# Rescheduled preamble (scale search, adjacency loads, hi/lo splits) and an in-place, stage-batched layer-norm tail on g_sb with regrouped waits

A Trainium2 kernel in raw Bass, reviewed for correctness before it was run.

## The reference

~~~python
import numpy as np
import jax
import jax.numpy as jnp
def _softmax(x, axis=-1):
    return jax.nn.softmax(x, axis=axis)
def _gelu(x):
    return jax.nn.gelu(x, approximate=True)
def _silu(x):
    return jax.nn.silu(x)
def _sigmoid(x):
    return jax.nn.sigmoid(x)
def _layernorm(x, axis=-1, eps=1e-05):
    m = jnp.mean(x, axis=axis, keepdims=True)
    v = jnp.var(x, axis=axis, keepdims=True)
    return (x - m) / jnp.sqrt(v + eps)
def _scatter_add(tgt, idx, src, axis=0):
    return tgt.at[idx].add(src)
def _segment_sum(src, seg, n):
    return jax.ops.segment_sum(src, seg, n)
kernel_name = 'mk_adj_resnorm_d1_adj_r2_177c25'
def setup_inputs(seed: int=0):
    np.random.seed(seed)
    _w = jnp.asarray
    def _rec_inputs():
        import jax
        import jax.numpy as jnp
        _gk = jax.random.key(seed)
        x = -0.0002928 + 1 * jax.random.normal(jax.random.fold_in(_gk, 1), (4096, 256), jnp.float32)
        _a = jax.random.bernoulli(jax.random.fold_in(_gk, 2), 0.000976562, (4096, 4096))
        _a = jnp.logical_or(_a, jnp.eye(4096, dtype=bool))
        _af = _a.astype(jnp.float32)
        adj = _af
        return (x, adj)
    x, adj = _rec_inputs()
    def _L0_gnn_setup():
        import jax, jax.numpy as jnp
        import numpy as np
        N = 4096
        F_IN = 256
        F_OUT = 256
        DENSITY = 0.01
        key = jax.random.key(seed)
        k_x, k_adj, k_w, k_b = jax.random.split(key, 4)
        input_features = jax.random.normal(k_x, (N, F_IN), dtype=jnp.float32)
        adj = (jax.random.uniform(k_adj, (N, N)) < DENSITY).astype(jnp.float32)
        idx = jnp.arange(N)
        adj = adj.at[idx, idx].set(1.0)
        W = jax.random.normal(k_w, (F_IN, F_OUT), dtype=jnp.float32) / np.sqrt(F_IN)
        b = jax.random.normal(k_b, (F_OUT,), dtype=jnp.float32) * 0.01
        return {'input_features': input_features, 'adj': adj, 'W': W, 'b': b}
    _L0_gnn_all = _L0_gnn_setup()
    _L0_gnn_in = {k: v for k, v in _L0_gnn_all.items() if k in ('W', 'b')}
    del _L0_gnn_all
    return {'x': x, 'adj': adj, 'L0_gnn_W': _L0_gnn_in['W'], 'L0_gnn_b': _L0_gnn_in['b']}
def reference(x, adj, L0_gnn_W, L0_gnn_b):
    import jax
    import jax.numpy as jnp
    def _L0_gnn_ref(input_features, adj, W, b):
        import jax, jax.numpy as jnp
        import numpy as np
        N = 4096
        F_IN = 256
        F_OUT = 256
        DENSITY = 0.01
        A = (adj != 0).astype(input_features.dtype)
        hidden = input_features @ W + b
        deg = jnp.sum(A, axis=0)
        return A @ hidden / deg[:, None]
    x = _layernorm(x + _L0_gnn_ref(x, adj, L0_gnn_W, L0_gnn_b), axis=-1)
    return x
_drawn_inputs = setup_inputs
def setup_inputs(seed=0):
    import zlib
    import numpy as np
    out = dict(_drawn_inputs(seed))
    spreads = {}
    factors = {'L0_gnn_b': 5.607}
    for name, (base, spread) in spreads.items():
        noise = np.random.default_rng([zlib.crc32(name.encode()), seed]).standard_normal(out[name].shape)
        drawn = base * np.exp(spread * noise) if base else spread * noise
        out[name] = jnp.asarray(drawn.astype(out[name].dtype))
    for name, factor in factors.items():
        out[name] = (out[name] * factor).astype(out[name].dtype)
    return out
~~~

## The kernel before

This version passed the check below.

~~~python
from contextlib import ExitStack
import concourse.bass as bass
from concourse import mybir
P = 128
QUADS = 4
QP = P // QUADS
WORD = 4
MARK = 4
STAGE = 4
RING = 8
BANKS = 4
X_CHUNKS = (1, 3, 4)
TURN, SPREAD, SPLIT = 4, 5, 6
MASK_AT, TURN_AT = 12, 13
EPS = 1e-5
F32, F16, F8 = mybir.dt.float32, mybir.dt.float16, mybir.dt.float8e5
U8, U16, U32 = mybir.dt.uint8, mybir.dt.uint16, mybir.dt.uint32
ALU, ACT, AX = mybir.AluOpType, mybir.ActivationFunctionType, mybir.AxisListType
def build(nc, x, adj, w, b, out):
    N, F = x.shape
    T = N // P
    GROUPS = T // WORD
    QC = N // QUADS
    KC = F // P
    PAIRS = T // 2
    X_FROM = [sum(X_CHUNKS[:c]) for c in range(len(X_CHUNKS) + 1)]
    PRELOAD = RING
    assert T % RING == 0 and RING % STAGE == 0 and RING % BANKS == 0 and F == 256 and T * MARK < 256
    assert QC == GROUPS * QP * WORD and STAGE == WORD
    split_after, k = [[] for _ in range(PAIRS + 1)], 0
    for u in range(SPLIT, PAIRS):
        while k <= u - 1 and len(split_after[u]) < 2:
            split_after[u].append(k)
            k += 1
    split_after[PAIRS] = list(range(k, PAIRS))
    x_v = x.rearrange("(q m a e) f -> q a m (e f)", q=QUADS, m=GROUPS, a=QP, e=WORD)
    out_v = out.rearrange("(q m a e) f -> m q a (e f)", q=QUADS, m=GROUPS, a=QP, e=WORD)
    adj_v = adj.rearrange("(r m a e) (q c) -> m e q a r c", r=QUADS, m=GROUPS, a=QP, e=WORD, q=QUADS)
    w_v = w.rearrange("(c p) f -> p c f", c=KC)
    with ExitStack() as ctx:
        def sb(name, shape, dt):
            return ctx.enter_context(nc.sbuf_tensor(name, shape, dt))
        def sem(name):
            return ctx.enter_context(nc.semaphore(name))
        agg = ctx.enter_context(nc.psum_tensor("agg", [P, BANKS, 2 * F], F32))
        xT_ps = ctx.enter_context(nc.psum_tensor("xT_ps", [P, 2, 2 * KC, P], F32))
        h_ps = ctx.enter_context(nc.psum_tensor("h_ps", [P, 2, 2, F], F32))
        x_sb = sb("x_sb", [P, T, F], F32)
        g_sb = sb("g_sb", [P, T, F], F32)
        parts = sb("parts", [P, T, 2 * F], F16)
        adj_f = sb("adj_f", [P, STAGE, QUADS, QC], F32)
        mask8 = sb("mask8", [P, QUADS, QC], U8)
        maskT = sb("maskT", [P, RING, GROUPS, P], U32)
        hilo = sb("hilo", [P, 2, 2 * F], F32)
        deg_acc = sb("deg_acc", [P, GROUPS, P], U32)
        stats = sb("stats", [P, WORD, 6], F32)
        mv = sb("mv", [P, 2, WORD, 2], F32)
        std = sb("std", [P, 2, WORD], F32)
        rstd = sb("rstd", [P, 2, WORD], F32)
        shift = sb("shift", [P, 2, WORD], F32)
        rdeg4 = sb("rdeg4", [P, T], F32)
        newton = sb("newton", [P, 2, WORD], F32)
        deg4 = sb("deg4", [P, T], F32)
        inv_deg = sb("inv_deg", [P, T], F32)
        x_max = sb("x_max", [P, GROUPS], F32)
        col = sb("col", [P, 12], F32)
        early = maskT[:, RING - 2:RING].rearrange("p r m n -> p (r m n)").bitcast(F32)
        w_sb = early[:, 0:KC * F].rearrange("p (c f) -> p c f", c=KC)
        b_sb = early[:, 512:512 + F]
        ident = early[:, 768:768 + P]
        ones = early[:, 896:896 + P]
        xT_sb = early[:, 1024:2048].rearrange("p (k j n) -> p k j n", k=2, j=2 * KC)
        y_sb = adj_f[:, 0].rearrange("p g c -> p (g c)")[:, 0:2 * WORD * F].rearrange(
            "p (k e f) -> p k e f", k=2, e=WORD)
        part_max, all_max, both_max = col[:, 0:2], col[:, 2:4], col[:, 4:6]
        b_max, lead, scale, unscale, eps = (col[:, i:i + 1] for i in range(6, 11))
        max_rows, max_cols = agg[0:1, 2, 0:2 * P].rearrange("p (k n) -> p k n", k=2), agg[:, 3, 0:2]
        w_landed = sem("w_landed")
        x_landed = [sem(f"x_landed{c}") for c in range(len(X_CHUNKS))]
        adj_landed = [sem(f"adj_landed{s}") for s in range(STAGE)]
        ident_zero, ident_ready = sem("ident_zero"), sem("ident_ready")
        zeros_ready = sem("zeros_ready")
        xT_ready, xT_copied = sem("xT_ready"), sem("xT_copied")
        h_ready, h_biased, x_maxed = sem("h_ready"), sem("h_biased"), sem("x_maxed")
        max_step, max_turned, max_spread = sem("max_step"), sem("max_turned"), sem("max_spread")
        scale_ready = sem("scale_ready")
        hi_ready, lo_ready = sem("hi_ready"), sem("lo_ready")
        mask_made, maskT_ready, deg_added = sem("mask_made"), sem("maskT_ready"), sem("deg_added")
        agg_full, agg_copied, g_ready = sem("agg_full"), sem("agg_copied"), sem("g_ready")
        deg_step = sem("deg_step")
        hi_added = sem("hi_added")
        y_ready, stats_ready, mv_ready = sem("y_ready"), sem("stats_ready"), sem("mv_ready")
        std_ready, newton_step, shift_ready = sem("std_ready"), sem("newton_step"), sem("shift_ready")
        out_ready, out_stored = sem("out_ready"), sem("out_stored")
        def load_adj(queue, m, e, quads):
            for q in quads:
                queue.dma_start(adj_f[q * QP:(q + 1) * QP, e], adj_v[m, e, q]).then_inc(adj_landed[e], 16)
        def load_x(queue, c, quads):
            for q in quads:
                queue.dma_start(x_sb[q * QP:(q + 1) * QP, X_FROM[c] * WORD:X_FROM[c + 1] * WORD, :],
                                x_v[q, :, X_FROM[c]:X_FROM[c + 1]]).then_inc(x_landed[c], 16)
        def x_chunk_of(group):
            return max(c for c in range(len(X_CHUNKS)) if X_FROM[c] <= group)
        block = ctx.enter_context(nc.Block())
        @block.sync
        def _(sp):
            load_x(sp, 0, (0, 1))
            sp.dma_start(w_sb, w_v).then_inc(w_landed, 16)
            for c in range(1, len(X_CHUNKS)):
                load_x(sp, c, (0, 1))
            for e in range(STAGE):
                load_adj(sp, 0, e, (0, 1))
            with sp.Fori(1, GROUPS) as m:
                for e in range(WORD):
                    sp.wait_ge(mask_made, WORD * m + (e - STAGE + 1))
                    load_adj(sp, m, e, (0, 1))
            with sp.Fori(0, GROUPS) as m:
                sp.wait_ge(out_ready, WORD * m + WORD)
                for q in range(QUADS):
                    sp.dma_start(out_v[m, q], g_sb[q * QP:(q + 1) * QP, bass.ts(m, WORD), :]).then_inc(out_stored, 16)
            sp.wait_ge(out_stored, 16 * QUADS * GROUPS)
        @block.gpsimd
        def _(pool):
            nc.gpsimd.memset(ident, 0.0).then_inc(ident_zero, 1)
            pool.wait_ge(ident_zero, 1)
            nc.gpsimd.affine_select(out=ident, in_=ident, compare_op=ALU.not_equal, fill=1.0, base=0,
                                    pattern=[[-1, P]], channel_multiplier=1).then_inc(ident_ready, 1)
            with pool.Fori(0, (T - WORD) // 2) as i:
                for j in range(2):
                    pool.wait_ge(agg_copied, 2 * i + (j + 1))
                    nc.gpsimd.tensor_tensor(g_sb[:, bass.ds(2 * i + j, 1), :], hilo[:, j:j + 1, 0:F], hilo[:, j:j + 1, F:2 * F],
                                            ALU.add).then_inc(g_ready, 1)
        @block.scalar
        def _(act):
            load_x(act, 0, (2, 3))
            act.dma_start(b_sb, b.rearrange("(a f) -> a f", a=1).broadcast_to([P, F])).then_inc(w_landed, 16)
            for c in range(1, len(X_CHUNKS)):
                load_x(act, c, (2, 3))
            def split_hi(u):
                act.wait_ge(h_biased, u + 1)
                nc.scalar.activation(parts[:, 2 * u:2 * u + 2, 0:F], g_sb[:, 2 * u:2 * u + 2, :],
                                     ACT.Copy, scale=scale).then_inc(hi_ready, 1)
            for u in range(PAIRS):
                act.wait_ge(xT_ready, u + 1)
                if u >= 2:
                    act.wait_ge(h_ready, u - 1)
                nc.scalar.copy(xT_sb[:, u % 2], xT_ps[:, u % 2]).then_inc(xT_copied, 1)
                if u % 2 == 0 and u // 2 < STAGE:
                    load_adj(act, 0, u // 2, (2, 3))
                for k in split_after[u]:
                    act.wait_ge(scale_ready, 1)
                    split_hi(k)
            for k in split_after[PAIRS]:
                split_hi(k)
            for t in range(STAGE, PRELOAD):
                act.wait_ge(mask_made, t - STAGE + 1)
                load_adj(act, t // WORD, t % WORD, (2, 3))
            def copy_aggregate(t, k):
                act.wait_ge(agg_full, t + 1)
                act.wait_ge(g_ready, t - 1)
                nc.scalar.copy(hilo[:, k % 2], agg[:, k]).then_inc(agg_copied, 1)
            def normalise(m):
                act.wait_ge(shift_ready, m + 1)
                for e in range(WORD):
                    nc.scalar.activation(g_sb[:, WORD * m + e, :], y_sb[:, m % 2, e, :], ACT.Identity,
                                         scale=rstd[:, m % 2, e:e + 1],
                                         bias=shift[:, m % 2, e:e + 1]).then_inc(out_ready, 1)
            def root(m):
                act.wait_ge(mv_ready, WORD * m + WORD)
                nc.scalar.activation(std[:, m % 2], mv[:, m % 2, :, 1], ACT.Sqrt, bias=eps).then_inc(std_ready, 1)
            for t in range(BANKS):
                act.wait_ge(agg_full, t + 1)
                if t >= 2:
                    act.wait_ge(g_ready, t - 1)
                nc.scalar.copy(hilo[:, t % 2], agg[:, t]).then_inc(agg_copied, 1)
                act.wait_ge(mask_made, t + PRELOAD - STAGE + 1)
                load_adj(act, (t + PRELOAD) // WORD, t % WORD, (2, 3))
            with act.Fori(1, GROUPS - PRELOAD // WORD) as m:
                for e in range(WORD):
                    copy_aggregate(WORD * m + e, e)
                    act.wait_ge(mask_made, WORD * m + (e + PRELOAD - STAGE + 1))
                    load_adj(act, m + PRELOAD // WORD, e, (2, 3))
            copies = list(range(T - PRELOAD, T - WORD))
            for t in copies[:2]:
                copy_aggregate(t, t % BANKS)
            for m in range(GROUPS):
                root(m)
                if m >= 1:
                    normalise(m - 1)
                if m + 2 < len(copies):
                    copy_aggregate(copies[m + 2], copies[m + 2] % BANKS)
            normalise(GROUPS - 1)
        @block.vector
        def _(dve):
            nc.vector.memset(deg_acc[:], 0).then_inc(zeros_ready, 1)
            nc.vector.memset(ones, 1.0).then_inc(zeros_ready, 1)
            nc.vector.memset(eps, EPS).then_inc(zeros_ready, 1)
            dve.wait_ge(w_landed, 32)
            def mask_bytes(t, r, turn, first):
                dve.wait_ge(adj_landed[r % STAGE], 16 * QUADS * (turn + 1))
                if not (first and r == 0):
                    dve.wait_ge(maskT_ready, t)
                nc.vector.tensor_scalar(mask8[:], adj_f[:, r % STAGE], 0.0, float(MARK), ALU.not_equal,
                                        ALU.mult).then_inc(mask_made, 1)
            def turn_mask(t, r, first):
                dve.wait_ge(mask_made, t + 1)
                if not first:
                    dve.wait_ge(agg_full, t - (RING - 1))
                nc.vector.transpose(
                    maskT[:, r].rearrange("p m (g a) -> p g m a", g=QUADS),
                    mask8[:].bitcast(U32).rearrange("p g (m a) -> p g m a", m=GROUPS)).then_inc(maskT_ready, 1)
            def count_edges(t, r, first):
                dve.wait_ge(maskT_ready, t + 1)
                if first and r == 0:
                    dve.wait_ge(zeros_ready, 3)
                else:
                    dve.wait_ge(deg_added, t)
                nc.vector.tensor_tensor(deg_acc[:].bitcast(U16), deg_acc[:].bitcast(U16),
                                        maskT[:, r].bitcast(U16), ALU.add).then_inc(deg_added, 1)
            def mask_slab(t, r, turn, first):
                mask_bytes(t, r, turn, first)
                turn_mask(t, r, first)
                count_edges(t, r, first)
            def hidden_pair(u):
                dve.wait_ge(h_ready, u + 1)
                nc.vector.tensor_tensor(g_sb[:, 2 * u:2 * u + 2, :], h_ps[:, u % 2],
                                        b_sb.rearrange("p (k f) -> p k f", k=1).broadcast_to([P, 2, F]),
                                        ALU.add).then_inc(h_biased, 1)
            def max_x(m):
                dve.wait_ge(x_landed[x_chunk_of(m)], 16 * QUADS)
                nc.vector.tensor_reduce(x_max[:, m:m + 1], x_sb[:, WORD * m:WORD * (m + 1), :], AX.XY, ALU.max,
                                        apply_absolute_value=True).then_inc(x_maxed, 1)
            def split_lo(u):
                dve.wait_ge(hi_ready, u + 1)
                nc.vector.scalar_tensor_tensor(out=parts[:, 2 * u:2 * u + 2, F:2 * F], in0=g_sb[:, 2 * u:2 * u + 2, :],
                                               scalar=scale, in1=parts[:, 2 * u:2 * u + 2, 0:F], op0=ALU.mult,
                                               op1=ALU.subtract).then_inc(lo_ready, 1)
            nc.vector.tensor_reduce(part_max[:, 1:2], w_sb, AX.XY, ALU.max,
                                    apply_absolute_value=True).then_inc(max_step, 1)
            nc.vector.tensor_reduce(b_max, b_sb, AX.X, ALU.max, apply_absolute_value=True).then_inc(max_step, 1)
            for u in range(PAIRS):
                hidden_pair(u)
                for m in range(2 * u, min(2 * u + 2, GROUPS)):
                    max_x(m)
                if u == TURN:
                    dve.wait_ge(x_maxed, GROUPS)
                    nc.vector.tensor_reduce(part_max[:, 0:1], x_max[:], AX.X, ALU.max).then_inc(max_step, 1)
                if u == SPREAD:
                    dve.wait_ge(max_turned, 1)
                    nc.vector.tensor_reduce(all_max[0:1], max_rows, AX.X, ALU.max).then_inc(max_step, 1)
                if u == SPLIT:
                    dve.wait_ge(max_spread, 1)
                    nc.vector.tensor_copy(both_max, max_cols).then_inc(max_step, 1)
                    dve.wait_ge(max_step, 5)
                    nc.vector.tensor_tensor(lead, both_max[:, 0:1], both_max[:, 1:2], ALU.mult).then_inc(max_step, 1)
                    dve.wait_ge(max_step, 6)
                    nc.vector.scalar_tensor_tensor(out=unscale, in0=lead, scalar=float(F), in1=b_max, op0=ALU.mult,
                                                   op1=ALU.add).then_inc(max_step, 1)
                    dve.wait_ge(max_step, 7)
                    nc.vector.tensor_scalar(lead, unscale, 2.0 ** -100, 2.0 ** 120, ALU.max, ALU.min).then_inc(max_step, 1)
                    dve.wait_ge(max_step, 8)
                    nc.vector.tensor_scalar(unscale.bitcast(U32), lead.bitcast(U32), 0x7F800000, None,
                                            ALU.bitwise_and).then_inc(max_step, 1)
                    dve.wait_ge(max_step, 9)
                    nc.vector.reciprocal(lead, unscale).then_inc(max_step, 1)
                    dve.wait_ge(max_step, 10)
                    nc.vector.tensor_scalar(scale, lead, 2.0 ** 14, None, ALU.mult).then_inc(scale_ready, 1)
                    dve.wait_ge(scale_ready, 1)
                for k in split_after[u]:
                    split_lo(k)
                if u == MASK_AT:
                    mask_bytes(0, 0, 0, True)
                if u == TURN_AT:
                    turn_mask(0, 0, True)
            for k in split_after[PAIRS]:
                split_lo(k)
            count_edges(0, 0, True)
            for r in range(1, RING):
                mask_slab(r, r, r // STAGE, True)
            with dve.Fori(1, T // RING) as i:
                for r in range(RING):
                    mask_slab(RING * i + r, r, (RING // STAGE) * i + r // STAGE, False)
            dve.wait_ge(deg_added, T)
            deg_bytes = deg_acc[:].bitcast(U8).rearrange("p m (i e) -> p m e i", e=WORD)
            nc.vector.tensor_reduce(deg4[:].rearrange("p (m e) -> p m e", e=WORD), deg_bytes,
                                    AX.X, ALU.add).then_inc(deg_step, 1)
            dve.wait_ge(deg_step, 1)
            nc.vector.reciprocal(rdeg4[:], deg4[:]).then_inc(deg_step, 1)
            dve.wait_ge(deg_step, 2)
            nc.vector.tensor_scalar(inv_deg[:], rdeg4[:], unscale, float(MARK), ALU.mult, ALU.mult).then_inc(deg_step, 1)
            dve.wait_ge(deg_step, 3)
            def row_stats(m, k, last=False):
                for e in range(WORD):
                    t = WORD * m + e
                    y, factor = y_sb[:, k, e, :], inv_deg[:, bass.ds(t, 1)]
                    if last:
                        dve.wait_ge(agg_full, t + 1)
                        nc.vector.scalar_tensor_tensor(out=y, in0=agg[:, e, 0:F], scalar=factor, in1=x_sb[:, t, :],
                                                       op0=ALU.mult, op1=ALU.add).then_inc(hi_added, 1)
                        dve.wait_ge(hi_added, e + 1)
                        nc.vector.scalar_tensor_tensor(out=y, in0=agg[:, e, F:2 * F], scalar=factor, in1=y,
                                                       op0=ALU.mult, op1=ALU.add).then_inc(y_ready, 1)
                    else:
                        dve.wait_ge(g_ready, t + 1)
                        nc.vector.scalar_tensor_tensor(out=y, in0=g_sb[:, bass.ds(t, 1), :], scalar=factor,
                                                       in1=x_sb[:, bass.ds(t, 1), :], op0=ALU.mult,
                                                       op1=ALU.add).then_inc(y_ready, 1)
                    dve.wait_ge(y_ready, t + 1)
                    nc.vector.bn_stats(stats[:, e, :], y_sb[:, k, e, :]).then_inc(stats_ready, 1)
                    dve.wait_ge(deg_step, 3)
                    dve.wait_ge(stats_ready, t + 1)
                    nc.vector.bn_aggr(mv[:, k, e, :], stats[:, e, :]).then_inc(mv_ready, 1)
            def row_factors(m, k):
                var, inv, t = mv[:, k, :, 1], rstd[:, k], newton[:, k]
                dve.wait_ge(std_ready, m + 1)
                nc.vector.reciprocal(std[:, k], std[:, k]).then_inc(newton_step, 1)
                dve.wait_ge(newton_step, 4 * m + 1)
                nc.vector.scalar_tensor_tensor(out=t, in0=var, scalar=EPS, in1=std[:, k], op0=ALU.add,
                                               op1=ALU.mult).then_inc(newton_step, 1)
                dve.wait_ge(newton_step, 4 * m + 2)
                nc.vector.scalar_tensor_tensor(out=inv, in0=t, scalar=-0.5, in1=std[:, k], op0=ALU.mult,
                                               op1=ALU.mult).then_inc(newton_step, 1)
                dve.wait_ge(newton_step, 4 * m + 3)
                nc.vector.scalar_tensor_tensor(out=inv, in0=inv, scalar=1.5, in1=std[:, k], op0=ALU.add,
                                               op1=ALU.mult).then_inc(newton_step, 1)
                dve.wait_ge(newton_step, 4 * m + 4)
                nc.vector.scalar_tensor_tensor(out=shift[:, k], in0=mv[:, k, :, 0], scalar=-1.0, in1=inv,
                                               op0=ALU.mult, op1=ALU.mult).then_inc(shift_ready, 1)
            row_stats(0, 0)
            row_stats(1, 1)
            row_factors(0, 0)
            with dve.Fori(1, GROUPS // 2 - 1) as i:
                for k in range(2):
                    dve.wait_ge(out_ready, WORD * (2 * i + (k - 1)))
                    row_stats(2 * i + k, k)
                    row_factors(2 * i + (k - 1), 1 - k)
            for m in (GROUPS - 2, GROUPS - 1):
                dve.wait_ge(out_ready, WORD * (m - 1))
                row_stats(m, m % 2, m == GROUPS - 1)
                row_factors(m - 1, 1 - m % 2)
            row_factors(GROUPS - 1, 1)
        @block.tensor
        def _(pe):
            pe.wait_ge(ident_ready, 1)
            pe.wait_ge(w_landed, 32)
            for u in range(PAIRS + 1):
                if u < PAIRS:
                    if 2 * u % WORD == 0 and 2 * u // WORD in X_FROM:
                        pe.wait_ge(x_landed[X_FROM.index(2 * u // WORD)], 16 * QUADS)
                    if u >= 2:
                        pe.wait_ge(xT_copied, u - 1)
                    for j in range(2 * KC):
                        last = nc.tensor.transpose(xT_ps[:, u % 2, j, :], x_sb[:, 2 * u + j // KC, (j % KC) * P:(j % KC + 1) * P], ident)
                    last.then_inc(xT_ready, 1)
                if u >= 1:
                    v = u - 1
                    pe.wait_ge(xT_copied, v + 1)
                    if v >= 2:
                        pe.wait_ge(h_biased, v - 1)
                    for k in range(2):
                        for c in range(KC):
                            last = nc.tensor.matmul(h_ps[:, v % 2, k, :], xT_sb[:, v % 2, KC * k + c, :], w_sb[:, c, :],
                                                    start=(c == 0), stop=(c == KC - 1))
                    last.then_inc(h_ready, 1)
                if u == TURN + 1:
                    pe.wait_ge(max_step, 3)
                    for k in range(2):
                        last = nc.tensor.transpose(max_rows[:, k, :], part_max[:, k:k + 1], ident)
                    last.then_inc(max_turned, 1)
                if u == SPREAD + 1:
                    pe.wait_ge(zeros_ready, 3)
                    pe.wait_ge(max_step, 4)
                    nc.tensor.matmul(max_cols, ones[0:1, :], all_max[0:1, :], start=True,
                                     stop=True).then_inc(max_spread, 1)
            def aggregate(t, r, first):
                if not first:
                    pe.reg_add(slabs_turned, slabs_turned, 1)
                    pe.reg_add(slabs_copied, slabs_copied, 1)
                    pe.wait_ge(lo_ready, PAIRS)
                    pe.wait_ge(maskT_ready, slabs_turned)
                    pe.wait_ge(agg_copied, slabs_copied)
                else:
                    pe.wait_ge(maskT_ready, t + 1)
                    if r >= BANKS:
                        pe.wait_ge(agg_copied, t - (BANKS - 1))
                for k in range(T):
                    if first and r == 0 and k % 2 == 0:
                        pe.wait_ge(lo_ready, k // 2 + 1)
                    words = maskT[:, r, k // WORD, :].bitcast(F8)
                    last = nc.tensor.matmul(agg[:, r % BANKS, :], words[:, k % WORD::WORD], parts[:, k, :],
                                            start=(k == 0), stop=(k == T - 1))
                last.then_inc(agg_full, 1)
            for r in range(RING):
                aggregate(r, r, True)
            slabs_turned, slabs_copied = pe.alloc_register("slabs_turned"), pe.alloc_register("slabs_copied")
            pe.reg_mov(slabs_turned, RING)
            pe.reg_mov(slabs_copied, RING - BANKS)
            with pe.Fori(1, T // RING) as i:
                for r in range(RING):
                    aggregate(RING * i + r, r, False)
_INS = ["x", "adj", "L0_gnn_W", "L0_gnn_b"]
_OUTS = [((4096, 256), "float32")]
def kernel(**inputs):
    import numpy as _np
    import concourse.bacc as _bacc
    from concourse import mybir as _mybir
    from concourse.bass_utils import run_bass_kernel_spmd as _run
    nc = _bacc.Bacc("TRN2", target_bir_lowering=False, num_devices=1)
    arrays, args = {}, []
    for name in _INS:
        a = _np.ascontiguousarray(inputs[name])
        arrays[f"in_{name}_dram"] = a
        args.append(nc.dram_tensor(f"in_{name}_dram", a.shape, _mybir.dt.from_np(a.dtype), kind="ExternalInput").ap())
    for i, (shape, dtype) in enumerate(_OUTS):
        dt = _mybir.dt.from_np(_np.dtype(dtype))
        args.append(nc.dram_tensor(f"out_{i}_dram", shape, dt, kind="ExternalOutput").ap())
    build(nc, *args)
    r = _run(nc, [arrays], core_ids=[0])
    got = tuple(r.results[0][f"out_{i}_dram"] for i in range(len(_OUTS)))
    return got[0]
~~~

## The change

The change shortens the dependent chains at both ends of the kernel. In the preamble it spreads the `x` maxima over eight steps, moves the scale search later, runs ScalarE's hi splits one step behind, and warms ScalarE's table with a small copy. In the tail it drops `y_sb` and computes the residual sum, statistics and normalisation in place in `g_sb`. Each group's four rows go through each vector stage together, and the wait for normalised rows moves to just before the factors are overwritten.

~~~diff
--- before.py
+++ after.py
@@ -9,10 +9,10 @@
 STAGE = 4
 RING = 8
 BANKS = 4
 X_CHUNKS = (1, 3, 4)
-TURN, SPREAD, SPLIT = 4, 5, 6
-MASK_AT, TURN_AT = 12, 13
+TURN, SPREAD, SPLIT = 8, 9, 10
+LOAD_AT = (1, 3, 5, 7)
 EPS = 1e-5
 F32, F16, F8 = mybir.dt.float32, mybir.dt.float16, mybir.dt.float8e5
 U8, U16, U32 = mybir.dt.uint8, mybir.dt.uint16, mybir.dt.uint32
 ALU, ACT, AX = mybir.AluOpType, mybir.ActivationFunctionType, mybir.AxisListType
@@ -69,12 +69,10 @@
         b_sb = early[:, 512:512 + F]
         ident = early[:, 768:768 + P]
         ones = early[:, 896:896 + P]
         xT_sb = early[:, 1024:2048].rearrange("p (k j n) -> p k j n", k=2, j=2 * KC)
-        y_sb = adj_f[:, 0].rearrange("p g c -> p (g c)")[:, 0:2 * WORD * F].rearrange(
-            "p (k e f) -> p k e f", k=2, e=WORD)
         part_max, all_max, both_max = col[:, 0:2], col[:, 2:4], col[:, 4:6]
-        b_max, lead, scale, unscale, eps = (col[:, i:i + 1] for i in range(6, 11))
+        b_max, lead, scale, unscale, eps, warm = (col[:, i:i + 1] for i in range(6, 12))
         max_rows, max_cols = agg[0:1, 2, 0:2 * P].rearrange("p (k n) -> p k n", k=2), agg[:, 3, 0:2]
         w_landed = sem("w_landed")
         x_landed = [sem(f"x_landed{c}") for c in range(len(X_CHUNKS))]
         adj_landed = [sem(f"adj_landed{s}") for s in range(STAGE)]
@@ -132,8 +130,10 @@
                                             ALU.add).then_inc(g_ready, 1)
         @block.scalar
         def _(act):
             load_x(act, 0, (2, 3))
+            act.wait_ge(zeros_ready, 1)
+            nc.scalar.copy(warm, eps)
             act.dma_start(b_sb, b.rearrange("(a f) -> a f", a=1).broadcast_to([P, F])).then_inc(w_landed, 16)
             for c in range(1, len(X_CHUNKS)):
                 load_x(act, c, (2, 3))
             def split_hi(u):
@@ -144,14 +144,15 @@
                 act.wait_ge(xT_ready, u + 1)
                 if u >= 2:
                     act.wait_ge(h_ready, u - 1)
                 nc.scalar.copy(xT_sb[:, u % 2], xT_ps[:, u % 2]).then_inc(xT_copied, 1)
-                if u % 2 == 0 and u // 2 < STAGE:
-                    load_adj(act, 0, u // 2, (2, 3))
-                for k in split_after[u]:
+                if u in LOAD_AT:
+                    load_adj(act, 0, LOAD_AT.index(u), (2, 3))
+                if u == SPLIT + 1:
                     act.wait_ge(scale_ready, 1)
+                for k in split_after[max(u - 1, 0)]:
                     split_hi(k)
-            for k in split_after[PAIRS]:
+            for k in split_after[PAIRS - 1] + split_after[PAIRS]:
                 split_hi(k)
             for t in range(STAGE, PRELOAD):
                 act.wait_ge(mask_made, t - STAGE + 1)
                 load_adj(act, t // WORD, t % WORD, (2, 3))
@@ -161,9 +162,9 @@
                 nc.scalar.copy(hilo[:, k % 2], agg[:, k]).then_inc(agg_copied, 1)
             def normalise(m):
                 act.wait_ge(shift_ready, m + 1)
                 for e in range(WORD):
-                    nc.scalar.activation(g_sb[:, WORD * m + e, :], y_sb[:, m % 2, e, :], ACT.Identity,
+                    nc.scalar.activation(g_sb[:, WORD * m + e, :], g_sb[:, WORD * m + e, :], ACT.Identity,
                                          scale=rstd[:, m % 2, e:e + 1],
                                          bias=shift[:, m % 2, e:e + 1]).then_inc(out_ready, 1)
             def root(m):
                 act.wait_ge(mv_ready, WORD * m + WORD)
@@ -191,11 +192,11 @@
                     copy_aggregate(copies[m + 2], copies[m + 2] % BANKS)
             normalise(GROUPS - 1)
         @block.vector
         def _(dve):
+            nc.vector.memset(eps, EPS).then_inc(zeros_ready, 1)
+            nc.vector.memset(ones, 1.0).then_inc(zeros_ready, 1)
             nc.vector.memset(deg_acc[:], 0).then_inc(zeros_ready, 1)
-            nc.vector.memset(ones, 1.0).then_inc(zeros_ready, 1)
-            nc.vector.memset(eps, EPS).then_inc(zeros_ready, 1)
             dve.wait_ge(w_landed, 32)
             def mask_bytes(t, r, turn, first):
                 dve.wait_ge(adj_landed[r % STAGE], 16 * QUADS * (turn + 1))
                 if not (first and r == 0):
@@ -239,17 +240,17 @@
                                     apply_absolute_value=True).then_inc(max_step, 1)
             nc.vector.tensor_reduce(b_max, b_sb, AX.X, ALU.max, apply_absolute_value=True).then_inc(max_step, 1)
             for u in range(PAIRS):
                 hidden_pair(u)
-                for m in range(2 * u, min(2 * u + 2, GROUPS)):
-                    max_x(m)
-                if u == TURN:
+                if u < GROUPS:
+                    max_x(u)
+                if u == TURN - 1:
                     dve.wait_ge(x_maxed, GROUPS)
                     nc.vector.tensor_reduce(part_max[:, 0:1], x_max[:], AX.X, ALU.max).then_inc(max_step, 1)
-                if u == SPREAD:
+                if u == TURN:
                     dve.wait_ge(max_turned, 1)
                     nc.vector.tensor_reduce(all_max[0:1], max_rows, AX.X, ALU.max).then_inc(max_step, 1)
-                if u == SPLIT:
+                if u == SPREAD:
                     dve.wait_ge(max_spread, 1)
                     nc.vector.tensor_copy(both_max, max_cols).then_inc(max_step, 1)
                     dve.wait_ge(max_step, 5)
                     nc.vector.tensor_tensor(lead, both_max[:, 0:1], both_max[:, 1:2], ALU.mult).then_inc(max_step, 1)
@@ -267,12 +268,10 @@
                     nc.vector.tensor_scalar(scale, lead, 2.0 ** 14, None, ALU.mult).then_inc(scale_ready, 1)
                     dve.wait_ge(scale_ready, 1)
                 for k in split_after[u]:
                     split_lo(k)
-                if u == MASK_AT:
-                    mask_bytes(0, 0, 0, True)
-                if u == TURN_AT:
-                    turn_mask(0, 0, True)
+            mask_bytes(0, 0, 0, True)
+            turn_mask(0, 0, True)
             for k in split_after[PAIRS]:
                 split_lo(k)
             count_edges(0, 0, True)
             for r in range(1, RING):
@@ -291,25 +290,30 @@
             dve.wait_ge(deg_step, 3)
             def row_stats(m, k, last=False):
                 for e in range(WORD):
                     t = WORD * m + e
-                    y, factor = y_sb[:, k, e, :], inv_deg[:, bass.ds(t, 1)]
+                    y, factor = g_sb[:, bass.ds(t, 1), :], inv_deg[:, bass.ds(t, 1)]
                     if last:
                         dve.wait_ge(agg_full, t + 1)
-                        nc.vector.scalar_tensor_tensor(out=y, in0=agg[:, e, 0:F], scalar=factor, in1=x_sb[:, t, :],
-                                                       op0=ALU.mult, op1=ALU.add).then_inc(hi_added, 1)
+                        nc.vector.scalar_tensor_tensor(out=g_sb[:, t, :], in0=agg[:, e, 0:F], scalar=factor,
+                                                       in1=x_sb[:, t, :], op0=ALU.mult,
+                                                       op1=ALU.add).then_inc(hi_added, 1)
                         dve.wait_ge(hi_added, e + 1)
-                        nc.vector.scalar_tensor_tensor(out=y, in0=agg[:, e, F:2 * F], scalar=factor, in1=y,
-                                                       op0=ALU.mult, op1=ALU.add).then_inc(y_ready, 1)
+                        nc.vector.scalar_tensor_tensor(out=g_sb[:, t, :], in0=agg[:, e, F:2 * F], scalar=factor,
+                                                       in1=g_sb[:, t, :], op0=ALU.mult,
+                                                       op1=ALU.add).then_inc(y_ready, 1)
                     else:
                         dve.wait_ge(g_ready, t + 1)
-                        nc.vector.scalar_tensor_tensor(out=y, in0=g_sb[:, bass.ds(t, 1), :], scalar=factor,
-                                                       in1=x_sb[:, bass.ds(t, 1), :], op0=ALU.mult,
-                                                       op1=ALU.add).then_inc(y_ready, 1)
+                        nc.vector.scalar_tensor_tensor(out=y, in0=y, scalar=factor, in1=x_sb[:, bass.ds(t, 1), :],
+                                                       op0=ALU.mult, op1=ALU.add).then_inc(y_ready, 1)
+                for e in range(WORD):
+                    t = WORD * m + e
+                    dve.wait_ge(deg_step, 3)
                     dve.wait_ge(y_ready, t + 1)
-                    nc.vector.bn_stats(stats[:, e, :], y_sb[:, k, e, :]).then_inc(stats_ready, 1)
+                    nc.vector.bn_stats(stats[:, e, :], g_sb[:, bass.ds(t, 1), :]).then_inc(stats_ready, 1)
+                for e in range(WORD):
                     dve.wait_ge(deg_step, 3)
-                    dve.wait_ge(stats_ready, t + 1)
+                    dve.wait_ge(stats_ready, WORD * m + (e + 1))
                     nc.vector.bn_aggr(mv[:, k, e, :], stats[:, e, :]).then_inc(mv_ready, 1)
             def row_factors(m, k):
                 var, inv, t = mv[:, k, :, 1], rstd[:, k], newton[:, k]
                 dve.wait_ge(std_ready, m + 1)
@@ -330,15 +334,18 @@
             row_stats(1, 1)
             row_factors(0, 0)
             with dve.Fori(1, GROUPS // 2 - 1) as i:
                 for k in range(2):
-                    dve.wait_ge(out_ready, WORD * (2 * i + (k - 1)))
+                    dve.wait_ge(std_ready, 2 * i + (k - 1))
                     row_stats(2 * i + k, k)
+                    dve.wait_ge(out_ready, WORD * (2 * i + (k - 2)))
                     row_factors(2 * i + (k - 1), 1 - k)
             for m in (GROUPS - 2, GROUPS - 1):
-                dve.wait_ge(out_ready, WORD * (m - 1))
+                dve.wait_ge(std_ready, m - 1)
                 row_stats(m, m % 2, m == GROUPS - 1)
+                dve.wait_ge(out_ready, WORD * (m - 2))
                 row_factors(m - 1, 1 - m % 2)
+            dve.wait_ge(out_ready, WORD * (GROUPS - 2))
             row_factors(GROUPS - 1, 1)
         @block.tensor
         def _(pe):
             pe.wait_ge(ident_ready, 1)
~~~

## The check

The check is the build for the chip, then a run in the instruction-level simulator with its race detector on. The run must end, and the outputs must be finite and agree with the reference within bounds. The ways it can end:

A. it passes
B. a data race: two accesses to the same memory (SBUF, PSUM or DRAM) that nothing orders, a PSUM bank conflict among them
C. a semaphore race: a wait that different increments can meet, or an increment or clear that is not ordered with a wait and can change what the wait sees
D. deadlock or hang: instructions wait on each other for ever, whether the build finds the cycle, the simulator stops, or the run times out
E. NaN or inf turns up in an output or on the way
F. wrong values: finite, but they differ from the reference by more than the check allows
G. a read of memory that was never written or still holds another tile's data, or an access out of bounds
H. the build refuses the kernel: no space, an operand or instruction that the hardware rules do not allow, or a check of the builder such as low-precision accumulation
I. the chip stops the program with an error

## The review, before the run

Constants: T=32, GROUPS=8, PAIRS=16. With SPLIT=10, `split_after[10..15]` hold two indices each (0–11) and `split_after[16]` holds 12–15.

**Preamble order (deadlock).**
- `part_max[:, 0:1]` is made at DVE u=7, after `max_x(0..7)`; `x_maxed` is then 8 and `max_step` 3.
- PE waits for that at u=9, after the v=8 matmuls. DVE u=8 needs `h_ready` 9 and `max_turned`, both from PE u=9.
- PE u=10 needs `max_step` 4 from DVE u=8. DVE u=9 needs `h_ready` 10 and `max_spread`, both from PE u=10, and then raises `scale_ready`.
- ACT waits for `scale_ready` at u=11, after its `xT_copied` increment, so PE is not held.
- DVE's `split_lo(0)` at u=10 needs ACT u=11. That needs `xT_ready` 12 (PE u=11 transposes) and `h_ready` 10. Neither needs DVE past u=9.
- The same one-step lag holds to u=15, where `split_lo(10)` and `split_lo(11)` wait on ACT's post-loop splits. Those need only `h_biased` up to 16, already given by `hidden_pair(15)`. No cycle.

**Split indices.** ACT runs `split_after[max(u - 1, 0)]` to index 14, then 15 and 16. Each k runs once, in order, so `hi_ready` k+1 still means pair k.

**Adjacency and masks.** `LOAD_AT.index(u)` gives e=0..3, so each `adj_landed[e]` still reaches 64. `mask_bytes(0…)` after the loop precedes every `mask_made` consumer without blocking one. The `early` overlay in maskT slots 6 and 7 is rewritten only after `hidden_pair(15)` saw `h_ready` 16.

**`zeros_ready`.** All three increments come from DVE in order, with `eps` first, so ACT's wait for 1 covers `nc.scalar.copy(warm, eps)`. `warm` is column 11 of a 12-wide `col`; nobody else uses it. The other waits on `zeros_ready` are for 3.

**`g_sb` in place.**
- Pool writes rows 0–27 and DVE waits `g_ready` t+1.
- DVE rewrites the row; `bn_stats` waits `y_ready` t+1.
- ACT reads and overwrites it after `shift_ready` m+1, which follows `bn_stats`, `bn_aggr` and `root`.
- SP stores after `out_ready` 4m+4.
- Rows 28–31 are never written by Pool. Their old hidden values were last read by `split_hi` and `split_lo`, before DVE's writes.

**`stats`, `mv`.** Four slots serve four rows. The next group's `bn_stats` follows a `y_ready` increment issued after the previous `bn_aggr`. `mv[:, k]` of group m−2 is read by `root(m-2)`. The new wait `std_ready` ≥ m−1 covers it: 1 for m=2, 6 for m=7. DVE's own reads in `row_factors(m-2)` come earlier in its queue than group m's `y_ready` increments, for which DVE waits before `bn_aggr`.

**`rstd`, `shift`.** This is the riskiest relaxation. In trip m, `row_factors(m-1, …)` overwrites the half read by `normalise(m-3)`. That needs 4(m−2) in `out_ready`, and the code waits `WORD * (2 * i + (k - 2))`. That is 0 for m=2 (nothing to protect), 4 for m=3 and 20 for m=7. The final `row_factors(7)` reuses group 5's half and waits 24. All exact.

**Tail deadlock.** ACT runs `root(m)`, then `normalise(m-1)`. `root(7)` needs `row_stats(7)`, which needs `row_factors(5)` and its 16 in `out_ready`. That is `normalise(3)`, before `root(5)`. `row_factors(7)` needs `normalise(5)`, which runs after `root(6)`. Copies of slabs 26 and 27 still follow `root(0)` and `normalise(0)`, so PE gets `agg_copied` 28.

**PSUM.** `max_rows` and `max_cols` stay in agg banks 2 and 3 and are read before `lo_ready` lets aggregation start. The last group reads bank e after `agg_full` 29+e.

**Numerics.** The arithmetic and operand precisions are unchanged.

**Least trusted place.** `bn_stats` now takes `g_sb[:, bass.ds(t, 1), :]`, a [P,1,F] operand with a runtime offset, where it had a static [P,F] one. The element count is still 256, and `scalar_tensor_tensor` already took such operands. A builder limit on shape or registers is the remaining doubt.

Chances: A 83%, B 4%, C 2%, D 3%, E 1%, F 2%, G 1%, H 4%, I 0%.

Forecast: A

## The result

The version passed the check.

## Which parts matter

Each of these was run through the same check:

- the change without its part at lines 73 to 136 (from `y_sb = adj_f[:, 0].rearrange("p g c -> p (g c)")[:, 0:2 * WORD * F].re`) of the kernel before: passed the check
- the change without its part at lines 195 to 197 (from `nc.vector.memset(deg_acc[:], 0).then_inc(zeros_ready, 1)`) of the kernel before: failed with a data race ("RaceCondition: Single-core race (core 0) / READ(col) without proper synchronization with prior op WRITE(col) which is DVE instruction #3, but this READ is only synchronized with DVE instructions through #1. / Prior Instruction I-510 : DVE Memset out=[dt.float32@col_set+10:[[12, 128], [1, 1]]] mode=Const constant=925353388  update:S[zeros_ready]++1")

## Why

The version passes because each new or relaxed wait still has an ordering behind it. One run with a part left out tests the new warm-copy wait directly. The rest is counted from the code.

**Warm copy and memset order (decided by a run).** ScalarE now runs `act.wait_ge(zeros_ready, 1)` and then `nc.scalar.copy(warm, eps)`. Three VectorE memsets raise `zeros_ready`, so the value 1 covers only the first of them. The change puts `nc.vector.memset(eps, EPS)` first.

With the old order kept, the check failed: "this READ is only synchronized with DVE instructions through #1", while the write is "DVE instruction #3". The write's `col_set+10` is `eps`, column 10 of `col`. The new order and the new wait therefore belong together. The run without the warm copy (and with the now unused `y_sb` definition back) passed, so that part is not needed for a right result.

**Scale search.** `max_x(u)` now runs once per step, so `x_maxed` reaches 8 at u=7. The reduction sits at `u == TURN - 1`, which is also 7. With TURN=7, VectorE would wait at u=6 for eight increments after issuing seven, and only it could issue the eighth. That would be a hang (not run).

PE then waits for `max_step` 3 at u=9 and 4 at u=10. VectorE supplies these at u=7 and u=8, ahead of anything that needs PE's later steps.

**Splits one step behind.** ScalarE uses `split_after[max(u - 1, 0)]`, so index 0 is visited twice, but that list is empty. Lists 15 and 16 follow the loop. Each pair is split once and in order, so `hi_ready` k+1 still means pair k.

**In-place rows.** The old `y_sb` had two halves, so `row_stats(m)` had to wait for `normalise(m-2)`. Each row now has its own place in `g_sb`. ScalarE overwrites a row after `act.wait_ge(shift_ready, m + 1)`, which comes after that group's `bn_stats` in VectorE order. The store waits for `out_ready` 4m+4.

Had `y_sb` stayed in use with the new waits, `row_stats(m)` would have had `std_ready` ≥ m−1 and `out_ready` ≥ 4(m−3) behind it. Neither covers `normalise(m-2)`, so a race would follow (not run).

**`mv`, `rstd`, `shift`.** `std_ready` ≥ m−1 means `root(m-2)` has read its half of `mv`. VectorE has already waited for that same value inside `row_factors(m-2)`. `out_ready` ≥ 4(m−2) means `normalise(m-3)` has read its half of `rstd` and `shift`. ScalarE issues `normalise(m-3)` before `root(m-1)`, so the `std_ready` ≥ m wait inside `row_factors(m-1)` follows it as well. By this count both explicit waits restate an existing order; removing them was not run.

**`stats`.** The four slots are reused by every group. The next group's `bn_stats` waits for a `y_ready` increment from an instruction placed after the previous `bn_aggr`.

**Not settled.** No run shows whether the kernel became faster. Apart from the two parts tried, no part was left out on its own.

## On a chip

The simulator pass shows neither a result on a chip nor any time saved. The Trainium skill's page "ScalarE: Activation LUTs" puts a table-set switch at about 2.7 µs, but nothing shown says whether the warm copy hides one here. The in-place VectorE and ScalarE updates of `g_sb` read and write the same addresses element by element in the code; no chip run of them is shown.

## The review in hindsight

The forecast of A was right. The step that carries most weight is "with `eps` first, so ACT's wait for 1 covers `nc.scalar.copy(warm, eps)`". The run with the old memset order failed with a race on exactly that read. The step-by-step trace of the scale search and the value-by-value check of the `out_ready` waits are also sound.

Two weightings were off. The review called the `rstd`/`shift` wait "the riskiest relaxation" and found it exact. It did not notice that, by the count above, ScalarE's own order already covers it: `normalise(m-3)` precedes `root(m-1)`, and `row_factors(m-1)` waits for that root. The `std_ready` wait before `row_stats(m)` likewise repeats one that `row_factors(m-2)` has made.

The least trusted place, `bn_stats` on a `[P,1,F]` operand with a runtime offset, was accepted by the build. The place shown to break under a small slip was the memset order, which the review closed in a few sentences without ranking it.

## What to carry to other kernels

When a new wait takes a low count on a semaphore raised by several instructions, check which instruction gives that count, and whether the producers run in a fixed order at all. If it is the wrong one, reorder the producers or wait for more. The failing run shows the slip with the old memset order; waiting for more was not run. When scratch halves are replaced by in-place rows, list again which buffers are still reused and which read of the old contents each remaining wait protects.
